# A change to a kernel

A Trainium2 kernel in raw Bass. Each change is traced through the code before it is run; then its result is given, and at the end why.

## The inputs

From the reference program:

~~~python
kernel_name = 'mk_flamingo_gated_d1_seqx_r8_35eb1a'
~~~

The reference program's inputs, by name, type and shape:

~~~text
x: float32 [32, 128, 128]
ctx_1024: float32 [32, 128, 128]
g_xattn: float32 [1]
g_ffn: float32 [1]
L0_ffn_in_proj_w: float32 [384, 128]
L0_ffn_in_proj_b: float32 [384]
L0_ffn_out_proj_w: float32 [128, 128]
L0_ffn_out_proj_b: float32 [128]
L0_ffn_gate_w: float32 [8, 128]
L0_ffn_gate_b: float32 [8]
L0_ffn_expert_w: float32 [8, 128, 128]
L0_ffn_expert_b: float32 [8, 128]
L0_ffn_ln1_w: float32 [128]
L0_ffn_ln1_b: float32 [128]
L0_ffn_ln2_w: float32 [128]
L0_ffn_ln2_b: float32 [128]
~~~

## The kernel

This version passes the check below. Parts that the changes do not touch are left out, as marked.

~~~python
from contextlib import ExitStack
import numpy as np
import concourse.bass as bass
from concourse import mybir
ALU = mybir.AluOpType
ACT = mybir.ActivationFunctionType
AX_X = mybir.AxisListType.X
F32 = mybir.dt.float32
BF16 = mybir.dt.bfloat16
P = 128
B = 32
H = 16
D = P // H
NE = 8
HALF = NE // 2
G = 2
GROUPS = B // G
TILES = G * 4
HEADS = 4
RING = 3
PARTS = 3
SLOTS = 7
MAX_ROW = 96
STACK_DMAS = 4
DELAY = 2
AV_DELAY = DELAY + 2
UNITS = 2 * GROUPS
X_BOUNDS = [0, 1, 2, 4, GROUPS]
EARLY, LATER = 4, 22
LATE = GROUPS - 2
X_LOOP = (4, 13)
Y_LOOP = (GROUPS + 3, UNITS - 1)
Z_LOOP = (5, GROUPS - 1)
SCALE = float(D) ** -0.5
EPS = 1e-5
MASKED = -1e30
def gated_block_kernel(nc, x, ctx_in, g_x, g_f, wq_t, wk_t, wv_t, wo_t, bq, bk, bv, bo,
# ... lines 38 to 40 left out
    with es:
        def sb(name, shape, dt=F32):
            return es.enter_context(nc.sbuf_tensor(name, shape, dt))
        def sem(name):
            return es.enter_context(nc.semaphore(name))
# ... lines 46 to 63 left out
        part_dram = [nc.dram_tensor(f"parts{i}", [2, PARTS, D, H * G * P], BF16, kind="Internal").ap()
# ... lines 65 to 79 left out
        def ps(name, shape, dt=F32):
            return es.enter_context(nc.psum_tensor(name, shape, dt))
# ... lines 82 to 102 left out
        def waits_end(eng, mark):
            eng.sem_inc(mark, 1)
        def steps(eng, body):
            def by_hand(a, b):
                for s in range(a, b):
                    body(s, s)
            def loop(a, b):
                with eng.Fori(a, b - RING + 1, RING) as i:
                    for k in range(RING):
                        body(i + k, a + k)
# ... lines 113 to 117 left out
        def has(c, lag):
            return 0 <= c - lag < UNITS
        def in_y(uc):
            return uc >= GROUPS
        def pair(t, u, uc):
            return t[:, bass.ds((u - (GROUPS if in_y(uc) else 0)) * G, G), :]
        def one(t, u, uc, b):
            return t[:, bass.ds((u - (GROUPS if in_y(uc) else 0)) * G + b, 1), :].rearrange("q o d -> q (o d)")
        def sp_attention(sp):
            def write_parts(u, uc):
                sp.wait_ge(split_s, (u + 1) * 4)
                if uc >= 1:
                    waits_end(sp, sp_mark)
                    sp.wait_ge(stack, u * STACK_DMAS * 16)
                sp.dma_start(part_dram[uc % RING].rearrange("o r d (h t) -> (d h) (o r) t", h=H),
                             part[:, :, :, :].rearrange("p o r t -> p (o r) t")).then_inc(pwr, 16)
# ... lines 134 to 146 left out
            def max_rows(u, uc, b):
                sp.wait_ge(mts_s, u * G + b + 1)
                sp.dma_start(qst[uc % RING][MAX_ROW:MAX_ROW + PARTS, :, b * P:(b + 1) * P],
                             mts[b][:, :]).then_inc(mdma[b], 16)
            def body(s, c):
                if has(c, 2):
                    max_rows(s - 2, c - 2, 1)
                if has(c, 0):
                    stacks(s, c)
                if has(c, 1):
                    max_rows(s - 1, c - 1, 0)
                if has(c, -1):
                    write_parts(s + 1, c + 1)
            steps(sp, body)
        def rstd_of(pool, v_in, v_eps, r_out, semaphore, k):
            pool.tensor_scalar(v_eps, v_in, 1.0, EPS, ALU.mult, ALU.add).then_inc(semaphore, 1)
            pool.wait_ge(semaphore, k + 1)
            pool.tensor_tensor(r_out, v_eps, mhalf[:, :], ALU.pow).then_inc(semaphore, 1)
        def pool_attention(pool):
            def norm_factor(u, uc):
                pool.wait_ge(stat, (u + 1) * 4)
                if uc >= 1:
                    pool.wait_ge(ln, u * G)
                waits_end(pool, pool_mark)
                rstd_of(pool, mv[:, :, 1], ve[:, :], rstd[:, :], rstd_s, u * 2)
# ... lines 172 to 186 left out
            def split_high(u, uc):
                pool.wait_ge(t32_s, (u + 1) * 2)
                if uc >= 1:
                    pool.wait_ge(pwr, u * 16)
                waits_end(pool, pool_mark)
                pool.tensor_scalar(part[:, :, 0, :], t32[:, :, :], 1.0, 0.0, ALU.mult, ALU.add).then_inc(split_s, 1)
                pool.wait_ge(split_s, u * 4 + 1)
                pool.tensor_tensor(r32[:, :, :], t32[:, :, :], part[:, :, 0, :], ALU.subtract).then_inc(split_s, 1)
            def split_low(u, uc):
                pool.wait_ge(split_s, u * 4 + 2)
                waits_end(pool, pool_mark)
                pool.tensor_scalar(part[:, :, 1, :], r32[:, :, :], 1.0, 0.0, ALU.mult, ALU.add).then_inc(split_s, 1)
                pool.wait_ge(split_s, u * 4 + 3)
                pool.tensor_tensor(part[:, :, 2, :], r32[:, :, :], part[:, :, 1, :], ALU.subtract).then_inc(split_s, 1)
# ... lines 201 to 215 left out
            def add_residual(u, uc, b):
                pool.wait_ge(norm, u * G + b + 1)
                waits_end(pool, pool_mark)
                row = one(x_all, u, uc, b)
                pool.tensor_tensor(row, row, ao[b][:, :], ALU.add).then_inc(res, 1)
            def body(s, c):
                if has(c, 2):
                    max_split(s - 2, c - 2, 1)
                if has(c, -1):
                    norm_factor(s + 1, c + 1)
                if has(c, 3) and not in_y(c - 3):
                    add_residual(s - 3, c - 3, 0)
                if has(c, -1) and in_y(c + 1):
                    rotate(s + 1, c + 1)
                if has(c, 1):
                    max_split(s - 1, c - 1, 0)
                if has(c, -1):
                    split_high(s + 1, c + 1)
                if has(c, -1):
                    split_low(s + 1, c + 1)
                if has(c, 3) and not in_y(c - 3):
                    add_residual(s - 3, c - 3, 1)
            def run(s, c):
                if c == LATE:
                    pool.wait_ge(c_late, 16 * LATER)
                body(s, c)
# ... lines 242 to 256 left out
            def project(u, uc):
                pe.wait_ge(txr_s, u - GROUPS + 1)
                pe.matmul(t_bank[:, 0:G * P], wq[:, :], txr[:, 0:G * P], start=True, stop=True)
                pe.matmul(t_bank[:, G * P:2 * G * P], wk[:, :], txr[:, 0:G * P],
                          start=True, stop=True).then_inc(proj, 1)
            def project_v(u, uc):
                pe.wait_ge(mts_s, (u - 1) * G)
                for b in range(G):
                    ins = pe.matmul(m_bank[:, b * P:(b + 1) * P], txr[:, (G + b) * P:(G + b + 1) * P], wv[:, :],
                                    start=True, stop=True)
                ins.then_inc(vproj, 1)
            def product(bank, t, uc, keys_first, rows, mask):
                b, r = t // 4, t % 4
                if mask is not None:
                    pe.matmul(bank[:, :], idb[:, :], mask[:, :].unsqueeze(1).broadcast_to([P, HEADS, P]),
                              start=True, stop=False, skip_group_check=True)
                for j in range(HEADS):
                    q = qst[uc % RING][0:rows, HEADS * r + j, b * P:(b + 1) * P]
                    k = kst[uc % RING][0:rows, HEADS * r + j, b * P:(b + 1) * P]
                    ins = pe.matmul(bank[:, j * P:(j + 1) * P], k if keys_first else q, q if keys_first else k,
                                    start=mask is None, stop=True, skip_group_check=mask is not None)
                return ins
            def scores(u, uc, t):
                if t == 0:
                    pe.wait_ge(stack, (u + 1) * STACK_DMAS * 16)
                if uc >= 1 or t >= 2:
                    pe.wait_ge(mx, u * TILES + t - 1)
                product(s_bank[t % 2], t, uc, False, MAX_ROW, mqk if in_y(uc) else None).then_inc(sc, 1)
            def scores_t(u, uc, t):
                if t % 4 == 0:
                    pe.wait_ge(mdma[t // 4], (u + 1) * 16)
                if uc >= 1 or t >= 2:
                    pe.wait_ge(ex, u * TILES + t - 1)
                product(st_bank[t % 2], t, uc, True, P, mkq if in_y(uc) else None).then_inc(st, 1)
# ... lines 291 to 305 left out
            def transpose_max(u, uc, b):
                pe.wait_ge(msplit, (u * G + b + 1) * 4)
                if b == 0 and in_y(uc + 1) and uc + 1 < UNITS:
                    pe.wait_ge(vy, u - GROUPS + 2)
                elif uc >= 1 or b:
                    pe.wait_ge(mts_s, u * G + b)
                waits_end(pe, pe_mark)
                pe.transpose(m_bank_b[0:PARTS * H, 0:P], mst[b][:, :, :].rearrange("q r h -> q (r h)"),
                             idb[:, :]).then_inc(mt, 1)
            def transpose_u(u, uc, b):
                pe.wait_ge(ucopy, u * G + b + 1)
                for r in range(4):
                    ins = pe.transpose(u_bank[b][:, r * P:(r + 1) * P], us[:, r, :], idf[:, :])
                ins.then_inc(ut, 1)
            def body(s, c):
                for t in range(TILES):
                    if has(c, 1):
                        scores(s - 1, c - 1, t)
                    lag, tt = (2, t - DELAY) if t >= DELAY else (3, t - DELAY + TILES)
                    if has(c, lag):
                        scores_t(s - lag, c - lag, tt)
                    lag, tt = (2, t - AV_DELAY) if t >= AV_DELAY else (3, t - AV_DELAY + TILES)
                    if has(c, lag):
                        av(s - lag, c - lag, tt)
                    if t == 1 and has(c, 2):
                        transpose_max(s - 2, c - 2, 1)
                    if t == 2 and has(c, 0) and in_y(c):
                        project_v(s, c)
                    if t == 0 and has(c, 3):
                        transpose_u(s - 3, c - 3, 0)
                    if t == 4 and has(c, -1):
                        transpose_inputs(s + 1, c + 1)
                    if t == 5:
                        if has(c, -1) and in_y(c + 1):
                            project(s + 1, c + 1)
                        if has(c, 1):
                            transpose_max(s - 1, c - 1, 0)
                    if t == 6 and has(c, 3):
                        transpose_u(s - 3, c - 3, 1)
            def run(s, c):
                if c == LATE:
                    pe.wait_ge(c_late, 16 * LATER)
                body(s, c)
            steps(pe, run)
        def act_attention(act):
            def copy_t(u, uc):
                act.wait_ge(tr, u + 1)
                if in_y(uc):
                    if uc > GROUPS:
                        act.wait_ge(vproj, u - GROUPS)
                    act.activation(txr[:, :], t_bank[:, :], ACT.Copy).then_inc(txr_s, 1)
                    return
                if uc >= 1:
                    act.wait_ge(split_s, u * 4)
                act.activation(t32[:, 0, :], t_bank[:, 0:G * P], ACT.Copy, scale=SCALE).then_inc(t32_s, 1)
                act.activation(t32[:, 1, :], t_bank[:, G * P:], ACT.Copy).then_inc(t32_s, 1)
            def copy_qk(u, uc):
                act.wait_ge(split_s, u * 4)
                act.wait_ge(proj, u - GROUPS + 1)
                act.activation(t32[:, 0, :], t_bank[:, 0:G * P], ACT.Identity, bias=bqsc[:, :],
                               scale=SCALE).then_inc(t32_s, 1)
                act.activation(t32[:, 1, :], t_bank[:, G * P:], ACT.Identity, bias=bks[:, :]).then_inc(t32_s, 1)
            def values(u, uc):
                if uc >= RING:
                    act.wait_ge(av_s, (u - RING + 1) * TILES)
                waits_end(act, act_mark)
                act.activation(vaug[uc % RING][:, :, :, 0:D],
                               pair(c_all, u, uc).rearrange("k b (h d) -> k b h d", d=D), ACT.Copy).then_inc(vx, 1)
            def keep(u, uc):
                act.wait_ge(ln, (u + 1) * G)
                waits_end(act, act_mark)
                act.activation(pair(xn2_all, u, uc), xn2[:, :, :], ACT.Copy).then_inc(kept, 1)
            def exp(u, uc, t):
                act.wait_ge(st, u * TILES + t + 1)
                if uc >= 1 or t >= 4:
                    act.wait_ge(av_s, u * TILES + t - 3)
                act.activation(pt[t % 4][:, :, :].rearrange("k j q -> k (j q)"), st_bank[t % 2][:, :],
                               ACT.Exp).then_inc(ex, 1)
            def copy_max(u, uc, b):
                act.wait_ge(mt, u * G + b + 1)
                if uc >= 1:
                    act.wait_ge(mdma[b], u * 16)
                act.activation(mts[b][:, :], m_bank_b[0:PARTS * H, 0:P], ACT.Copy).then_inc(mts_s, 1)
            def copy_u(u, uc, b):
                act.wait_ge(av_s, u * TILES + 4 * b + 4)
                if uc >= 1 or b:
                    act.wait_ge(ut, u * G + b)
                act.activation(us[:, :, :].rearrange("p r q -> p (r q)"), u_bank[b][:, :], ACT.Copy).then_inc(ucopy, 1)
            def body(s, c):
                for t in range(TILES):
                    lag, tt = (2, t - DELAY) if t >= DELAY else (3, t - DELAY + TILES)
                    if has(c, lag):
                        exp(s - lag, c - lag, tt)
                    if t == 1 and has(c, 2):
                        copy_max(s - 2, c - 2, 1)
                    if t == 4 and has(c, -1):
                        if in_y(c + 1):
                            keep(s + 1, c + 1)
                        copy_t(s + 1, c + 1)
                    if t == 4 and has(c, 3):
                        copy_u(s - 3, c - 3, 1)
                    if t == 5:
                        if has(c, -1) and in_y(c + 1):
                            copy_qk(s + 1, c + 1)
                        if has(c, 1):
                            copy_max(s - 1, c - 1, 0)
                    if t == 5 and has(c, 0) and not in_y(c):
                        values(s, c)
                    if t == 7 and has(c, 2):
                        copy_u(s - 2, c - 2, 0)
            def run(s, c):
                if c == LATE:
                    act.wait_ge(c_late, 16 * LATER)
                    act.activation(bqsc[:, :], bqs[:, :], ACT.Copy, scale=SCALE).then_inc(c_bq, 1)
                    act.wait_ge(c_bq, 1)
                body(s, c)
# ... lines 422 to 435 left out
                waits_end(dve, dve_mark)
                for b in range(G):
                    dve.bn_aggr(mv[:, b, :], stats[:, b, :]).then_inc(stat, 1)
                if not in_y(uc):
                    if uc >= 1:
                        dve.wait_ge(tr, u)
                    waits_end(dve, dve_mark)
                    for b in range(G):
                        dve.tensor_copy(cp[:, b, :].rearrange("k (d h) -> k h d", d=D),
                                        one(c_all, u, uc, b).rearrange("k (h d) -> k h d", d=D)
                                        ).then_inc(perm, 1)
            def apply_norm(u, uc):
                dve.wait_ge(rstd_s, (u + 1) * 2)
                if uc >= 1:
                    dve.wait_ge(tr, u)
                if uc > GROUPS:
                    dve.wait_ge(kept, u - GROUPS)
                    dve.wait_ge(rope, (u - GROUPS) * 4)
                waits_end(dve, dve_mark)
                for b in range(G):
                    row = one(x_all, u, uc, b)
                    dst = xn2[:, b, :]
                    if not in_y(uc):
                        dst = xp[:, b, :].rearrange("q (d h) -> q h d", d=D)
                        row = row.rearrange("q (h d) -> q h d", d=D)
                    dve.tensor_scalar(dst, row, mv[:, b, 0:1], rstd[:, b:b + 1],
                                      ALU.subtract, ALU.mult).then_inc(ln, 1)
            def values(u, uc):
                dve.wait_ge(vproj, u - GROUPS + 1)
                dve.wait_ge(av_s, (u - RING + 1) * TILES)
                dve.tensor_tensor(vaug[uc % RING][:, :, :, 0:D],
                                  m_bank[:, 0:G * P].rearrange("k (b h d) -> k b h d", b=G, d=D),
                                  bvb[:, :].rearrange("k (h d) -> k h d", d=D).unsqueeze(1)
                                  .broadcast_to([P, G, H, D]), ALU.add).then_inc(vy, 1)
            def maxima(u, uc, t):
                b, r = t // 4, t % 4
                dve.wait_ge(sc, u * TILES + t + 1)
                if uc >= 1 and t % 4 == 0:
                    dve.wait_ge(msplit, ((u - 1) * G + b + 1) * 4)
                dve.tensor_reduce(nm[b][:, HEADS * r:HEADS * (r + 1)],
                                  s_bank[t % 2][:, :].rearrange("q (j k) -> q j k", j=HEADS),
                                  AX_X, ALU.max, negate=True).then_inc(mx, 1)
            def normalise(u, uc, b):
                view = u_bank[b][:, :].rearrange("q (h w) -> q h w", w=32)
                dve.wait_ge(ut, u * G + b + 1)
                dve.reciprocal(rec[b][:, :], view[:, :, D]).then_inc(rec_s, 1)
                dve.wait_ge(rec_s, u * G + b + 1)
                rb = rec[b][:, :].unsqueeze(2).broadcast_to([P, H, D])
                if in_y(uc):
                    waits_end(dve, dve_mark)
                    dve.tensor_tensor(one(att_all, u, uc, b).rearrange("q (h d) -> q h d", d=D),
                                      view[:, :, 0:D], rb, ALU.mult).then_inc(norm, 1)
                else:
                    if uc >= 1:
                        dve.wait_ge(res, (u - 1) * G + b + 1)
                    dve.scalar_tensor_tensor(out=ao[b][:, :].rearrange("q (h d) -> q h d", d=D),
                                             in0=view[:, :, 0:D], scalar=tg[:, 0:1], in1=rb,
                                             op0=ALU.mult, op1=ALU.mult).then_inc(norm, 1)
            def body(s, c):
                for t in range(TILES):
                    if has(c, 1):
                        maxima(s - 1, c - 1, t)
                    if t == 0 and has(c, -1):
                        statistics(s + 1, c + 1)
                    if t == 1 and has(c, 3):
                        normalise(s - 3, c - 3, 0)
                    if t == 2 and has(c, -1):
                        apply_norm(s + 1, c + 1)
                    if t == 4 and has(c, 0) and in_y(c):
                        values(s, c)
                    if t == 6 and has(c, 3):
                        normalise(s - 3, c - 3, 1)
            def run(s, c):
                if c == LATE:
                    dve.wait_ge(c_late, 16 * LATER)
                body(s, c)
            steps(dve, run)
        def two(name, shape):
            return [sb(f"{name}{i}", shape) for i in range(2)]
        W = G * P
        zat = two("z_att", [P, G, P])
        zo_t = two("z_att_t", [P, W])
        zh = two("z_h", [P, G, P])
        zst = two("z_stats", [P, G, 6]); zmv = two("z_mv", [P, G, 2]); zve = two("z_ve", [P, G]); zrs = two("z_rstd", [P, G])
        zn = two("z_n", [P, G, P])
        zw = sb("z_nw", [P, G, P]); zx1 = two("z_x1", [P, G, P])
        zx1t = two("z_x1_t", [P, W])
        zl = sb("z_logit", [P, G, NE]); zm = sb("z_max", [P, G]); zp = sb("z_exps", [P, G, NE])
        zs = sb("z_sum", [P, G]); zr = sb("z_rsum", [P, G])
        zc = sb("z_greater", [P, G, NE, NE]); zd = sb("z_before", [P, G, NE, NE]); zk = sb("z_rank", [P, G, NE])
        zt = sb("z_top", [P, G, NE]); zg = two("z_gates", [P, G, NE]); zgt = two("z_gates_t", [NE, W])
        zacc = [sb(f"z_acc{j}", [P, G, P]) for j in range(2)]
        zst2 = sb("z_stats2_", [P, G, 6]); zmv2 = sb("z_mv2_", [P, G, 2]); zve2 = sb("z_ve2_", [P, G])
        zrs2 = sb("z_rstd2_", [P, G]); zy = sb("z_y2", [P, G, P]); zyw = sb("z_yw", [P, G, P])
        zsum = sb("z_x1_moe", [P, G, P]); zyg = sb("z_gated", [P, G, HALF, P]); zyb = sb("z_ywb", [P, G, P]); zo = two("z_o", [P, G, P])
        z_at = sem("z_att_copied"); z_ot = sem("z_att_transposed"); z_otc = sem("z_att_t_copied")
        z_proj = sem("z_projected"); z_h = sem("z_ln1_steps"); z_rs = sem("z_rstd_steps")
        z_n = sem("z_normalised"); z_x1 = sem("z_x1_steps")
        z_nt = sem("z_n_transposed"); z_x1c = sem("z_x1_t_copied"); z_lg = sem("z_logits_ready")
        z_gate = sem("z_gate_steps"); z_exp = sem("z_gate_exp"); z_gt = sem("z_gates_transposed")
        z_gtc = sem("z_gates_t_copied"); z_y = [sem(f"z_experts{k}") for k in range(2)]; z_yg = sem("z_experts_gated"); z_yb = sem("z_expert_bias")
        z_acc = sem("z_accumulated"); z_rs2 = sem("z_rstd2_steps"); z_y2s = sem("z_normalised2")
        z_fin = sem("z_final_steps"); z_out = sem("z_stored")
        H1 = 1 + 2 * G
        GATE = 12
        ACC = G * HALF + 1 + 2 * G
        FIN = 3
        def z_steps(eng, body):
            for s in range(-1, Z_LOOP[0]):
                body(s, s)
            with eng.Fori(Z_LOOP[0], Z_LOOP[1] - 1, 2) as i:
                body(i, Z_LOOP[0])
                body(i + 1, Z_LOOP[0] + 1)
            for s in range(Z_LOOP[1], GROUPS + 4):
                body(s, s)
        def in_z(c, lag):
            return 0 <= c - lag < GROUPS
        def zpair(t, g):
            return t[:, bass.ds(g * G, G), :]
        def z_sp(sp):
            def body(s, c):
                if in_z(c, 3):
                    sp.wait_ge(z_fin, (s - 2) * FIN)
                    if c > 3:
                        waits_end(sp, sp_mark)
                        sp.wait_ge(z_out, (s - 3) * 16)
                    waits_end(sp, sp_mark)
                    sp.dma_start(out.rearrange("b s d -> s b d")[:, bass.ds((s - 3) * G, G), :],
                                 zo[(c - 3) % 2][:, :, :]).then_inc(z_out, 16)
            z_steps(sp, body)
            sp.wait_ge(z_out, 16 * GROUPS)
        def z_pe(pe):
            def project(g, gc):
                i = gc % 2
                pe.wait_ge(z_at, g + 1)
                if gc >= 2:
                    pe.wait_ge(z_x1c, g - 1)
                for b in range(G):
                    ins = pe.transpose(t_bank[:, b * P:(b + 1) * P], zat[i][:, b, :], idf[:, :])
                ins.then_inc(z_ot, 1)
                pe.wait_ge(z_otc, g + 1)
                if gc >= 1:
                    pe.wait_ge(z_h, (g - 1) * H1 + 1)
                for b in range(G):
                    dst = m_bank[:, b * P:(b + 1) * P]
                    pe.matmul(dst, zo_t[i][:, b * P:(b + 1) * P], wo[:, :], start=True, stop=False)
                    ins = pe.matmul(dst, onerow[:, :], bob[:, :], start=False, stop=True)
                ins.then_inc(z_proj, 1)
            def transpose_n(g, gc):
                i = gc % 2
                pe.wait_ge(z_n, (g + 1) * G)
                for b in range(G):
                    ins = pe.transpose(t_bank[:, b * P:(b + 1) * P], zn[i][:, b, :], idf[:, :])
                ins.then_inc(z_nt, 1)
            def logits(g, gc):
                i = gc % 2
                pe.wait_ge(z_x1c, g + 1)
                if gc >= 1:
                    pe.wait_ge(z_gate, (g - 1) * GATE + 1)
                for b in range(G):
                    ins = pe.matmul(u_bank[1][:, b * NE:(b + 1) * NE], zx1t[i][:, b * P:(b + 1) * P], gwt[:, :],
                                    start=True, stop=True)
                ins.then_inc(z_lg, 1)
            def experts(g, gc, k):
                i = gc % 2
                if gc >= 1:
                    if k == 0:
                        pe.wait_ge(z_acc, (g - 1) * ACC + G * HALF)
                    else:
                        pe.wait_ge(z_yg, g)
                for b in range(G):
                    ins = pe.matmul(e_bank[b][k][:, :], zx1t[i][:, b * P:(b + 1) * P],
                                    ewt[:, k * 512:(k + 1) * 512], start=True, stop=True)
                ins.then_inc(z_y[k], 1)
            def gates_t(g, gc):
                i = gc % 2
                pe.wait_ge(z_gate, (g + 1) * GATE)
                if gc >= 1:
                    pe.wait_ge(z_acc, (g - 1) * ACC + G * HALF + 1)
                for b in range(G):
                    ins = pe.transpose(u_bank[0][0:NE, W + b * P:W + (b + 1) * P], zg[i][:, b, :], idf[:, :])
                ins.then_inc(z_gt, 1)
            def gated_sum(g, gc):
                i = gc % 2
                pe.wait_ge(z_gtc, g + 1)
                pe.wait_ge(z_yg, g + 1)
                for b in range(G):
                    dst = u_bank[0][:, b * P:(b + 1) * P]
                    pe.matmul(dst, zgt[i][:, b * P:(b + 1) * P], ebs[:, :], start=True, stop=False)
                    for e in range(HALF):
                        ins = pe.matmul(dst, idf[:, :], zyg[:, b, e, :], start=False, stop=e == HALF - 1)
                ins.then_inc(z_yb, 1)
            def body(s, c):
                if in_z(c, 0):
                    project(s, c)
                if in_z(c, 1):
                    transpose_n(s - 1, c - 1)
                    logits(s - 1, c - 1)
                if in_z(c, 2):
                    gates_t(s - 2, c - 2)
                    gated_sum(s - 2, c - 2)
                if in_z(c, 1):
                    experts(s - 1, c - 1, 1)
                    experts(s - 1, c - 1, 0)
            z_steps(pe, body)
        def z_act(act):
            def fetch(g, gc):
                i = gc % 2
                if gc >= 2:
                    act.wait_ge(z_ot, g - 1)
                waits_end(act, act_mark)
                act.activation(zat[i][:, :, :], zpair(att_all, g), ACT.Copy).then_inc(z_at, 1)
            def copy_att(g, gc):
                i = gc % 2
                act.wait_ge(z_ot, g + 1)
                if gc >= 2:
                    act.wait_ge(z_proj, g - 1)
                act.activation(zo_t[i][:, :], t_bank[:, 0:W], ACT.Copy).then_inc(z_otc, 1)
            def copy_x1(g, gc):
                i = gc % 2
                act.wait_ge(z_nt, g + 1)
                if gc >= 2:
                    act.wait_ge(z_y[0], g - 1)
                act.activation(zx1t[i][:, :], t_bank[:, 0:W], ACT.Identity, bias=l1bc[:, :],
                               scale=l1wc[:, :]).then_inc(z_x1c, 1)
            def gates_exp(g, gc):
                act.wait_ge(z_gate, g * GATE + 3)
                act.activation(zp[:, :, :], zl[:, :, :], ACT.Exp).then_inc(z_exp, 1)
            def copy_gates(g, gc):
                i = gc % 2
                act.wait_ge(z_gt, g + 1)
                if gc >= 2:
                    act.wait_ge(z_yb, g - 1)
                act.activation(zgt[i][:, :], u_bank[0][0:NE, W:2 * W], ACT.Copy).then_inc(z_gtc, 1)
            def gate_experts(g, gc):
                i = gc % 2
                act.wait_ge(z_gate, (g + 1) * GATE)
                act.wait_ge(z_y[1], g + 1)
                if gc >= 1:
                    act.wait_ge(z_yb, g)
                for b in range(G):
                    for e in range(HALF):
                        ins = act.activation(zyg[:, b, e, :], e_bank[b][1][:, e * P:(e + 1) * P], ACT.Copy,
                                             scale=zg[i][:, b, HALF + e:HALF + e + 1])
                ins.then_inc(z_yg, 1)
            def body(s, c):
                if in_z(c, 2):
                    gates_exp(s - 2, c - 2)
                if in_z(c, 0):
                    copy_att(s, c)
                if in_z(c, 1):
                    copy_x1(s - 1, c - 1)
                if in_z(c, 2):
                    gate_experts(s - 2, c - 2)
                    copy_gates(s - 2, c - 2)
                if in_z(c, -1):
                    fetch(s + 1, c + 1)
            z_steps(act, body)
        def z_dve(dve):
            def attention_sum(g, gc):
                i = gc % 2
                dve.wait_ge(z_proj, g + 1)
                waits_end(dve, dve_mark)
                dve.tensor_tensor(zh[i][:, :, :], m_bank[:, 0:W].rearrange("q (b d) -> q b d", b=G),
                                  zpair(xn2_all, g), ALU.add).then_inc(z_h, 1)
                dve.wait_ge(z_h, g * H1 + 1)
                waits_end(dve, dve_mark)
                for b in range(G):
                    dve.bn_stats(zst[i][:, b, :], zh[i][:, b, :]).then_inc(z_h, 1)
                dve.wait_ge(z_h, g * H1 + 1 + G)
                waits_end(dve, dve_mark)
                for b in range(G):
                    dve.bn_aggr(zmv[i][:, b, :], zst[i][:, b, :]).then_inc(z_h, 1)
            def normalise1(g, gc):
                i = gc % 2
                dve.wait_ge(z_rs, (g + 1) * 2)
                if gc >= 2:
                    dve.wait_ge(z_nt, g - 1)
                    dve.wait_ge(z_x1, (g - 2) * 2 + 1)
                for b in range(G):
                    dve.tensor_scalar(zn[i][:, b, :], zh[i][:, b, :], zmv[i][:, b, 0:1], zrs[i][:, b:b + 1],
                                      ALU.subtract, ALU.mult).then_inc(z_n, 1)
            per_seq = [P, G, NE]
            def shift_logits(g, gc):
                k = g * GATE
                dve.wait_ge(z_lg, g + 1)
                dve.tensor_tensor(zl[:, :, :], u_bank[1][:, 0:G * NE].rearrange("q (b e) -> q b e", b=G),
                                  gbb[:, :].unsqueeze(1).broadcast_to(per_seq), ALU.add).then_inc(z_gate, 1)
                dve.wait_ge(z_gate, k + 1)
                dve.tensor_reduce(zm[:, :], zl[:, :, :], AX_X, ALU.max, negate=True).then_inc(z_gate, 1)
                dve.wait_ge(z_gate, k + 2)
                dve.tensor_tensor(zl[:, :, :], zl[:, :, :], zm[:, :].unsqueeze(2).broadcast_to(per_seq),
                                  ALU.add).then_inc(z_gate, 1)
            def gating(g, gc):
                i = gc % 2
                k = g * GATE
                dve.wait_ge(z_exp, g + 1)
                for b in range(G):
                    mine = zp[:, b, :].unsqueeze(2).broadcast_to([P, NE, NE])
                    other = zp[:, b, :].unsqueeze(1).broadcast_to([P, NE, NE])
                    dve.tensor_tensor(zc[:, b, :, :], other, mine, ALU.is_gt).then_inc(z_gate, 1)
                    dve.tensor_tensor(zd[:, b, :, :], other, mine, ALU.is_equal).then_inc(z_gate, 1)
                dve.tensor_reduce(zs[:, :], zp[:, :, :], AX_X, ALU.add).then_inc(z_gate, 1)
                dve.wait_ge(z_gate, k + 7)
                dve.tensor_tensor(zd[:, :, :, :], zd[:, :, :, :], lower[:, :, :].unsqueeze(1)
                                  .broadcast_to([P, G, NE, NE]), ALU.mult).then_inc(z_rank, 1)
                dve.wait_ge(z_rank, g * 2 + 1)
                dve.tensor_tensor(zd[:, :, :, :], zd[:, :, :, :], zc[:, :, :, :], ALU.add).then_inc(z_rank, 1)
                dve.wait_ge(z_gate, k + 8)
                dve.reciprocal(zr[:, :], zs[:, :]).then_inc(z_gate, 1)
                dve.wait_ge(z_rank, g * 2 + 2)
                dve.tensor_reduce(zk[:, :, :], zd[:, :, :, :], AX_X, ALU.add).then_inc(z_gate, 1)
                dve.wait_ge(z_gate, k + 10)
                dve.scalar_tensor_tensor(out=zt[:, :, :], in0=zk[:, :, :], scalar=1.5, in1=zp[:, :, :],
                                         op0=ALU.is_lt, op1=ALU.mult).then_inc(z_gate, 1)
                dve.wait_ge(z_gate, k + 11)
                dve.tensor_tensor(zg[i][:, :, :], zt[:, :, :], zr[:, :].unsqueeze(2).broadcast_to(per_seq),
                                  ALU.mult).then_inc(z_gate, 1)
            def experts(g, gc):
                i = gc % 2
                k = g * ACC
                dve.wait_ge(z_x1, (g + 1) * 2)
                dve.wait_ge(z_gate, (g + 1) * GATE)
                dve.wait_ge(z_y[0], g + 1)
                for e in range(HALF):
                    for b in range(G):
                        if e >= 1:
                            dve.wait_ge(z_acc, k + (e - 1) * G + b + 1)
                        dve.scalar_tensor_tensor(
                            out=zacc[e % 2][:, b, :], in0=e_bank[b][0][:, e * P:(e + 1) * P],
                            scalar=zg[i][:, b, e:e + 1], in1=zacc[(e + 1) % 2][:, b, :] if e else zx1[i][:, b, :],
                            op0=ALU.mult, op1=ALU.add).then_inc(z_acc, 1)
            def all_experts(g, gc):
                k = g * ACC
                dve.wait_ge(z_yb, g + 1)
                dve.wait_ge(z_acc, k + G * HALF)
                dve.tensor_tensor(zsum[:, :, :], u_bank[0][:, 0:W].rearrange("q (b d) -> q b d", b=G),
                                  zacc[(HALF - 1) % 2][:, :, :], ALU.add).then_inc(z_acc, 1)
                dve.wait_ge(z_acc, k + G * HALF + 1)
                waits_end(dve, dve_mark)
                for b in range(G):
                    dve.bn_stats(zst2[:, b, :], zsum[:, b, :]).then_inc(z_acc, 1)
                dve.wait_ge(z_acc, k + 1 + G * HALF + G)
                waits_end(dve, dve_mark)
                for b in range(G):
                    dve.bn_aggr(zmv2[:, b, :], zst2[:, b, :]).then_inc(z_acc, 1)
            def normalise2(g, gc):
                dve.wait_ge(z_rs2, (g + 1) * 2)
                if gc >= 1:
                    dve.wait_ge(z_fin, (g - 1) * FIN + 1)
                for b in range(G):
                    dve.tensor_scalar(zy[:, b, :], zsum[:, b, :], zmv2[:, b, 0:1], zrs2[:, b:b + 1],
                                      ALU.subtract, ALU.mult).then_inc(z_y2s, 1)
            def body(s, c):
                if in_z(c, 2):
                    shift_logits(s - 2, c - 2)
                if in_z(c, 3):
                    all_experts(s - 3, c - 3)
                if in_z(c, 1):
                    normalise1(s - 1, c - 1)
                if in_z(c, 2):
                    gating(s - 2, c - 2)
                if in_z(c, 3):
                    normalise2(s - 3, c - 3)
                if in_z(c, 2):
                    experts(s - 2, c - 2)
                if in_z(c, 0):
                    attention_sum(s, c)
            z_steps(dve, body)
        z_rank = sem("z_rank_steps")
        def z_pool(pool):
            def x1(g, gc):
                i = gc % 2
                pool.wait_ge(z_n, (g + 1) * G)
                pool.tensor_tensor(zw[:, :, :], zn[i][:, :, :], l1w[:, :].unsqueeze(1).broadcast_to([P, G, P]),
                                   ALU.mult).then_inc(z_x1, 1)
                pool.wait_ge(z_x1, g * 2 + 1)
                if gc >= 2:
                    pool.wait_ge(z_acc, (g - 2) * ACC + G)
                pool.tensor_tensor(zx1[i][:, :, :], zw[:, :, :], l1b[:, :].unsqueeze(1).broadcast_to([P, G, P]),
                                   ALU.add).then_inc(z_x1, 1)
            def final(g, gc):
                i = gc % 2
                k = g * FIN
                pool.wait_ge(z_y2s, (g + 1) * G)
                pool.tensor_tensor(zyw[:, :, :], zy[:, :, :], l2w[:, :].unsqueeze(1).broadcast_to([P, G, P]),
                                   ALU.mult).then_inc(z_fin, 1)
                pool.wait_ge(z_fin, k + 1)
                pool.tensor_tensor(zyb[:, :, :], zyw[:, :, :], l2b[:, :].unsqueeze(1).broadcast_to([P, G, P]),
                                   ALU.add).then_inc(z_fin, 1)
                pool.wait_ge(z_fin, k + 2)
                if gc >= 2:
                    pool.wait_ge(z_out, (g - 1) * 16)
                waits_end(pool, pool_mark)
                pool.tensor_tensor(zo[i][:, :, :], zyb[:, :, :], zpair(x_all, g), ALU.add).then_inc(z_fin, 1)
            def factor1(g, gc):
                i = gc % 2
                pool.wait_ge(z_h, (g + 1) * H1)
                if gc >= 2:
                    pool.wait_ge(z_n, (g - 1) * G)
                waits_end(pool, pool_mark)
                rstd_of(pool, zmv[i][:, :, 1], zve[i][:, :], zrs[i][:, :], z_rs, g * 2)
            def factor2(g, gc):
                pool.wait_ge(z_acc, (g + 1) * ACC)
                waits_end(pool, pool_mark)
                rstd_of(pool, zmv2[:, :, 1], zve2[:, :], zrs2[:, :], z_rs2, g * 2)
            def body(s, c):
                if in_z(c, 3):
                    factor2(s - 3, c - 3)
                if in_z(c, 1):
                    x1(s - 1, c - 1)
                if in_z(c, 3):
                    final(s - 3, c - 3)
                if in_z(c, 0):
                    factor1(s, c)
            z_steps(pool, body)
        e_bank = [[s_bank[0], s_bank[1]], [st_bank[0], st_bank[1]]]
        SETS = 3 * RING + 5
        block = es.enter_context(nc.Block())
        @block.sync
        def _(sp):
            def row(dst, src, semaphore):
                n = src.shape[0]
                sp.dma_start(dst, src.rearrange("(o n) -> o n", o=1).broadcast_to([dst.shape[0], n])
                             ).then_inc(semaphore, 16)
            def inputs(i):
                part_of = slice(G * X_BOUNDS[i], G * X_BOUNDS[i + 1])
                for dst, src in ((x_all, x), (c_all, ctx_in)):
                    sp.dma_start(dst[:, part_of, :], src.rearrange("b s d -> s b d")[:, part_of, :]
                                 ).then_inc(x_in[i], 16)
            inputs(0)
            sp.dma_start(idf[:, :], ident).then_inc(c_dma, 16)
            row(gates[:, 0:1], g_x, c_dma)
            row(gates[:, 1:2], g_f, c_dma)
            sp.dma_start(idb[:, :], identb).then_inc(c_dma, 16)
            for i in range(1, len(x_in)):
                inputs(i)
            for dst, src in ((mqk, mask_qk), (mkq, mask_kq), (wq, wq_t), (wk, wk_t),
                             (wv, wv_t), (wo, wo_t), (gwt, gate_t), (ewt, exp_t), (ebs, exp_b),
                             (cost, cos_t), (sint, sin_t)):
                sp.dma_start(dst[:, :], src).then_inc(c_late, 16)
            for dst, src in ((bqs, bq), (bks, bk), (l1wc, ln1w), (l1bc, ln1b)):
                sp.dma_start(dst[:, :], src.rearrange("(n o) -> n o", o=1)).then_inc(c_late, 16)
            for dst, src in ((bvb, bv), (bob, bo), (gbb, gate_b), (l1w, ln1w), (l1b, ln1b), (l2w, ln2w), (l2b, ln2b)):
                row(dst[:, :], src, c_late)
            sp.wait_ge(c_set, SETS)
            sp_attention(sp)
            z_sp(sp)
        @block.gpsimd
        def _(pool):
            for i in range(1):
                pool.memset(kst[i][:, :, :], 1.0).then_inc(c_set, 1)
            pool.wait_ge(c_set, SETS)
            pool_attention(pool)
            for t in (l2w, l2b):
                pool.tensor_scalar(t[:, :], t[:, :], tg[:, 1:2], 0.0, ALU.mult, ALU.add).then_inc(c_l2, 1)
            pool.wait_ge(c_l2, 2)
            z_pool(pool)
        @block.tensor
        def _(pe):
            pe.wait_ge(c_dma, 16 * EARLY)
            pe.wait_ge(c_set, SETS)
            pe_attention(pe)
            pe.wait_ge(norm, G * UNITS)
            pe.wait_ge(mts_s, G * UNITS)
            z_pe(pe)
        @block.scalar
        def _(act):
            act.wait_ge(c_one, 1)
            for i in range(1, RING):
                act.activation(kst[i][:, :, :].rearrange("r h t -> r (h t)"),
                               ones[:, :].broadcast_to([P, H * G * P]), ACT.Copy).then_inc(c_set, 1)
            act.wait_ge(c_dma, 16 * EARLY)
            act.activation(tg[:, :], gates[:, :], ACT.Tanh).then_inc(c_tanh, 1)
            act.wait_ge(c_set, SETS)
            act_attention(act)
            act.wait_ge(norm, G * UNITS)
            z_act(act)
        @block.vector
        def _(dve):
            dve.memset(ones[:, :], 1.0).then_inc(c_one, 1)
            dve.memset(mhalf[:, :], -0.5).then_inc(c_set, 1)
            dve.memset(onerow[:, :], 1.0).then_inc(c_set, 1)
            dve.memset(lower[:, :, :], 0.0).then_inc(c_set, 1)
            for b in range(G):
                dve.memset(u_bank[b][:, :], 0.0).then_inc(c_set, 1)
            for i in range(RING):
                dve.memset(qst[i][:, :, :], 0.0).then_inc(c_set, 1)
                dve.memset(vaug[i][:, :, :, :], 1.0).then_inc(c_set, 1)
            dve.wait_ge(c_set, SETS)
            for e in range(1, NE):
                last = dve.memset(lower[:, e, 0:e], 1.0)
            last.then_inc(c_low, 1)
            dve.wait_ge(c_low, 1)
            dve.wait_ge(c_tanh, 1)
            dve_attention(dve)
            z_dve(dve)
def kernel(**inputs):
    import ml_dtypes
    import concourse.bacc as _bacc
    from concourse.bass_utils import run_bass_kernel_spmd as _run
    a = {k: np.asarray(v) for k, v in inputs.items()}
    w_in, b_in = a["L0_ffn_in_proj_w"], a["L0_ffn_in_proj_b"]
    def rows_dh(w):
        return w.reshape((H, D) + w.shape[1:]).swapaxes(0, 1).reshape(w.shape)
    inv_freq = (1.0 / np.float32(10000.0) ** (np.arange(0, D, 2, dtype=np.float32) / np.float32(D))).astype(np.float32)
    angle = np.arange(P, dtype=np.float32)[:, None] * inv_freq[None, :]
    cos_t = np.tile(np.repeat(np.cos(angle), 2, axis=1), (1, H)).astype(np.float32)
    sign = np.tile(np.array([-1.0, 1.0], np.float32), D // 2)
    sin_t = np.tile(np.repeat(np.sin(angle), 2, axis=1) * sign, (1, H)).astype(np.float32)
    eye = np.eye(P, dtype=np.float32)
    later = np.triu(np.ones((P, P), np.float32), 1) * np.float32(MASKED)
    arrays = {
        "x": a["x"], "ctx_in": a["ctx_1024"], "g_x": a["g_xattn"], "g_f": a["g_ffn"],
        "wq_t": rows_dh(w_in[0:P]).T, "wk_t": rows_dh(w_in[P:2 * P]).T, "wv_t": w_in[2 * P:].T,
        "wo_t": a["L0_ffn_out_proj_w"].T,
        "bq": rows_dh(b_in[0:P]), "bk": rows_dh(b_in[P:2 * P]), "bv": b_in[2 * P:], "bo": a["L0_ffn_out_proj_b"],
        "gate_t": a["L0_ffn_gate_w"].T, "gate_b": a["L0_ffn_gate_b"],
        "exp_t": a["L0_ffn_expert_w"].transpose(2, 0, 1).reshape(P, NE * P), "exp_b": a["L0_ffn_expert_b"],
        "ln1w": a["L0_ffn_ln1_w"], "ln1b": a["L0_ffn_ln1_b"], "ln2w": a["L0_ffn_ln2_w"], "ln2b": a["L0_ffn_ln2_b"],
        "cos_t": cos_t, "sin_t": sin_t, "ident": eye, "identb": eye.astype(ml_dtypes.bfloat16),
        "mask_qk": later.astype(ml_dtypes.bfloat16), "mask_kq": later.T.astype(ml_dtypes.bfloat16),
    }
    nc = _bacc.Bacc("TRN2", target_bir_lowering=False, num_devices=1)
    feed, aps = {}, []
    for name, value in arrays.items():
        value = np.ascontiguousarray(value)
        feed[name] = value
        aps.append(nc.dram_tensor(name, value.shape, mybir.dt.from_np(value.dtype), kind="ExternalInput").ap())
    aps.append(nc.dram_tensor("out", (B, P, P), F32, kind="ExternalOutput").ap())
    gated_block_kernel(nc, *aps)
    return _run(nc, [feed], core_ids=[0]).results[0]["out"]
~~~

## The check

Each version is built for the chip and then run in the instruction-level simulator with its race detector on. The run must end, and the outputs must be finite and agree with the reference within bounds. A version can fail by a data race, a semaphore race, a deadlock, NaN or inf, wrong values, a read of memory that it has not written, or a refusal by the build. The simulator fills memory that was never written with NaN and refuses most reads of bytes that still belong to an earlier tile.

## Change 1, to the kernel above

~~~diff
--- before.py
+++ after.py
@@ -633,10 +633,12 @@
                     logits(s - 1, c - 1)
                 if in_z(c, 2):
                     gates_t(s - 2, c - 2)
+                if in_z(c, 1):
+                    experts(s - 1, c - 1, 0)
+                if in_z(c, 2):
                     gated_sum(s - 2, c - 2)
                 if in_z(c, 1):
                     experts(s - 1, c - 1, 1)
-                    experts(s - 1, c - 1, 0)
             z_steps(pe, body)
         def z_act(act):
             def fetch(g, gc):
@@ -655,7 +657,7 @@
                 i = gc % 2
                 act.wait_ge(z_nt, g + 1)
                 if gc >= 2:
-                    act.wait_ge(z_y[0], g - 1)
+                    act.wait_ge(z_y[1], g - 1)
                 act.activation(zx1t[i][:, :], t_bank[:, 0:W], ACT.Identity, bias=l1bc[:, :],
                                scale=l1wc[:, :]).then_inc(z_x1c, 1)
             def gates_exp(g, gc):
@@ -769,6 +771,8 @@
                 k = g * ACC
                 dve.wait_ge(z_yb, g + 1)
                 dve.wait_ge(z_acc, k + G * HALF)
+                if gc >= 1:
+                    dve.wait_ge(z_y2s, g * G)
                 dve.tensor_tensor(zsum[:, :, :], u_bank[0][:, 0:W].rearrange("q (b d) -> q b d", b=G),
                                   zacc[(HALF - 1) % 2][:, :, :], ALU.add).then_inc(z_acc, 1)
                 dve.wait_ge(z_acc, k + G * HALF + 1)
@@ -789,16 +793,16 @@
             def body(s, c):
                 if in_z(c, 2):
                     shift_logits(s - 2, c - 2)
-                if in_z(c, 3):
-                    all_experts(s - 3, c - 3)
                 if in_z(c, 1):
                     normalise1(s - 1, c - 1)
                 if in_z(c, 2):
                     gating(s - 2, c - 2)
                 if in_z(c, 3):
-                    normalise2(s - 3, c - 3)
+                    all_experts(s - 3, c - 3)
                 if in_z(c, 2):
                     experts(s - 2, c - 2)
+                if in_z(c, 3):
+                    normalise2(s - 3, c - 3)
                 if in_z(c, 0):
                     attention_sum(s, c)
             z_steps(dve, body)
@@ -840,10 +844,10 @@
                 waits_end(pool, pool_mark)
                 rstd_of(pool, zmv2[:, :, 1], zve2[:, :], zrs2[:, :], z_rs2, g * 2)
             def body(s, c):
+                if in_z(c, 1):
+                    x1(s - 1, c - 1)
                 if in_z(c, 3):
                     factor2(s - 3, c - 3)
-                if in_z(c, 1):
-                    x1(s - 1, c - 1)
                 if in_z(c, 3):
                     final(s - 3, c - 3)
                 if in_z(c, 0):
~~~

### Trace

1. Hunks in order.
 - PE body: `experts(s - 1, c - 1, 0)` moves between `gates_t` and `gated_sum`. It touches e_bank[b][0] = s_bank[0]/st_bank[0], zx1t and z_y[0].
 - `copy_x1`: the wait changes from z_y[0] to z_y[1], guarding zx1t[i].
 - `all_experts`: adds `dve.wait_ge(z_y2s, g * G)` before the zsum write.
 - DVE body: `all_experts` moves after `gating`, and `normalise2` moves after `experts`. Buffers: zsum, zst2, zmv2, zacc, zg, u_bank[0].
 - Pool body: `x1` moves before `factor2`. Buffers: zw, zx1, zve2, zrs2.

2. Constants: ACC = 8+1+4 = 13, GATE = 12, FIN = 3. PE step s is now project(s), transpose_n/logits(s-1), gates_t(s-2), experts0(s-1), gated_sum(s-2), experts1(s-1). Does experts0 overwrite a bank still being read? At s=1 g=0 has no z_acc wait, but `pe.wait_ge(norm, G * UNITS)` precedes z_pe, past all attention reads of these banks. At s=5, g=4: z_acc >= 3*13+8 = 47, the last of DVE experts(3). All e_bank[b][0] reads are finished.

3. Could that wait close a cycle? At s=5, DVE experts(3) sits behind shift_logits(3), normalise1(4), gating(3) and all_experts(2). These need logits(3), gates_exp(3), factor1(4) and gated_sum(2). PE ran gated_sum(2) at s=4, and experts0(3), which DVE experts(3) needs, also at s=4. Nothing asks for gated_sum(3), so PE proceeds.

4. u_bank[0]: gates_t(3) waits z_acc >= 2*13+9 = 35, the u_bank[0] read of all_experts(2), now after gating(3). Gating(3) needs only z_exp and its own steps, so no loop arises. ACT reads columns W:2W, and `pe.wait_ge(z_gtc, g + 1)` holds gated_sum until then. DVE reads after z_yb. The interposed matmuls use other banks, so no accumulation group in u_bank[0] is split.

5. copy_x1(4) writes zx1t[0] after z_y[1] >= 3, experts1(2). Its readers are logits(2), experts0(2), experts1(2), and experts1 is now last. The Trainium skill's TensorE page says MATMULs start and complete in program order, so this increment covers all three. Keeping z_y[0] would have left experts1 uncovered; the swap matches the new order. PE step 3 supplies it before ACT step 5.

6. DVE step s: shift_logits(s-2), normalise1(s-1), gating(s-2), all_experts(s-3), experts(s-2), normalise2(s-3), attention_sum(s). Is zg[i] still protected now that gating precedes all_experts? Gating(3) at s=5 writes zg[1], last used for g=1. DVE passed all_experts(1) at s=4 on z_yb >= 2. That is gated_sum(1), which waited z_yg >= 2 and z_gtc >= 2. So ACT and PE reads of zg[1] ended. DVE's own reads ended by z_acc >= 1*13+8.

7. zsum: normalise2(1) reads it at s=4; all_experts(2) at s=5 writes after z_y2s >= 4, exactly both increments of groups 0 and 1. At s=4, gc=1 waits 2; at s=3, gc=0 waits nothing; at s=18, g=15 waits 30. The loop starts at c=5 with gc=2, so the guard is emitted. The producer is always one DVE step earlier.

8. zmv2/zrs2: bn_aggr(2) overwrites zmv2 after that same wait, and normalise2(1) itself followed z_rs2, so Pool had read it. Factor2(2) writes zrs2 only after z_acc >= 39, implying the z_y2s wait passed. zst2 is reached behind z_acc k+9. zy keeps its z_fin wait.

9. z_acc order remains experts(g) 8, all_experts(g) 5, experts(g+1). After bn_aggr(2) the count is 39, then experts(3) makes 40 and up, from a FIFO queue. zacc[1], read by all_experts(2), is rewritten at e=1 after z_acc >= 40. No other increment can meet these waits.

10. normalise2(s-3) behind experts(s-2): at s=5 experts(3) needs x1(3), which Pool does at s=4. Pool then is at final(1), needing normalise2(1), DVE s=4. No mutual wait.

11. Pool at s=5: x1(4), factor2(2), final(2), factor1(5). x1(4) needs normalise1(4), now early on DVE, and z_acc >= 2*13+2 = 28 from experts(2), DVE s=4, covering zx1[0]. zw is rewritten only after factor1's own z_rs wait, which follows the previous x1. zve2 and zyw also have semaphore waits between uses.

12. Tail: at s=17 experts(15) runs with z_y[0]=16 from PE s=16; gated_sum(15) runs at s=17; s=18 all_experts(15), normalise2, final. s=19 is empty. Operands, types and space are unchanged; the added wait resembles normalise1's three.

13. The riskiest access is the zsum rewrite against normalise2 of the previous group, closed by `dve.wait_ge(z_y2s, g * G)`; next is zx1t, closed by z_y[1]. The omitted lines do not carry these hazards. The forecast is a pass.

Verdict before the run: it passes the check (chance of passing: 93 in 100).

### Result

The version passed the check.

## Why change 1 passed

A near version failed with a data race:

~~~text
RaceCondition: Single-core race (core 0)
WRITE(z_x1_moe) without proper synchronization with prior op READ(z_x1_moe) which is DVE instruction #1211, but this WRITE is only synchronized with DVE instructions through #1210.
[cut]
~~~

From that version to this one:

~~~diff
--- before.py
+++ after.py
@@ -772,4 +772,6 @@
                 dve.wait_ge(z_yb, g + 1)
                 dve.wait_ge(z_acc, k + G * HALF)
+                if gc >= 1:
+                    dve.wait_ge(z_y2s, g * G)
                 dve.tensor_tensor(zsum[:, :, :], u_bank[0][:, 0:W].rearrange("q (b d) -> q b d", b=G),
                                   zacc[(HALF - 1) % 2][:, :, :], ALU.add).then_inc(z_acc, 1)
~~~

`zsum` is read by `normalise2` of one group and overwritten by `all_experts` of the next.

In the kernel before the change, `normalise2` stood ahead of `experts(s - 2, c - 2)`. The next `dve.wait_ge(z_acc, k + G * HALF)` therefore waited for DVE instructions issued after the reads. The skill's strict FIFO for VectorE makes that enough.

Now `experts` stands first, so that wait stops one block short. On most trips the self-waits in `attention_sum`, `shift_logits` and `gating` still fall between the read and the write. At c = 18 none of them is issued: `normalise2` of group 14 ends step 17 and `all_experts` of group 15 comes next. The added `dve.wait_ge(z_y2s, g * G)` waits for 30, both reads of each of groups 0 to 14.

The near version differs only by lacking that wait. Its message names a write and a read of `z_x1_moe`, with the read at #1211 and synchronisation through #1210. Likely #1210 is the last `experts` instruction and #1211 the first `normalise2` read, at this last trip; the message does not name the group. The rule, that a same-engine overwrite on VectorE needs synchronisation reaching the last read, comes from the message.

On a chip. No chip run of this version is shown, and a pass in the simulator leaves that open.

The trace in hindsight. The forecast was right. Step 7 decided it, with the waits counted as 2, 4 and 30 and the producer one DVE step earlier; the recount agrees. One sentence of step 5 is false: keeping `z_y[0]` would not have left `experts` with k = 1 uncovered. `copy_x1` of group 4 also waits `z_nt` >= 5, and that `transpose_n` runs at PE step 5, after the `experts` matmuls of group 2 at step 3, so by the program order that step 5 itself cites they were already covered. The swap to `z_y[1]` is harmless but not needed. Step 7 did not single out the trip at c = 18, where no other DVE self-wait separates read and write. The pass settles, for the checker, the doubts on `zx1t` (step 5), `zg` (step 6) and `zmv2` and `zrs2` (step 8), and the possible cycles of steps 3, 4 and 10. No step rested on left-out lines.

To carry over. When blocks on one engine are reordered, check which later instruction's increment used to imply that a buffer's last read was done, and check the drain trips separately, because blocks that supplied incidental waits are no longer issued there.
